# A change to a kernel

A Trainium2 kernel in raw Bass. Each change is traced through the code before it is run; then its result is given, and at the end why.

## The inputs

From the reference program:

~~~python
kernel_name = 'mk_hybrid_d4_jaxref_r8_7088c0'
~~~

The reference program's inputs, by name, type and shape:

~~~text
L0_attn_a_x: float32 [4, 512, 128]
L0_attn_a_c_attn_w: float32 [384, 128]
L0_attn_a_c_attn_b: float32 [384]
L0_attn_a_q2l_w: float32 [32, 8]
L0_attn_a_q2l_b: float32 [32]
L0_attn_a_kv2l_w: float32 [32, 8]
L0_attn_a_kv2l_b: float32 [32]
L0_attn_a_l2o_w: float32 [8, 32]
L0_attn_a_l2o_b: float32 [8]
L0_attn_a_wqk_w: float32 [32, 32]
L0_attn_a_wqk_b: float32 [32]
L0_attn_a_cproj_w: float32 [128, 128]
L0_attn_a_cproj_b: float32 [128]
L0_attn_b_w_qkv: float32 [384, 128]
L0_attn_b_w_fc: float32 [128, 128]
L0_attn_b_b_fc: float32 [128]
L0_attn_b_gamma: float32 [128]
L0_attn_b_beta: float32 [128]
L0_ffn_Wg: float32 [128, 8]
L0_ffn_W1: float32 [8, 128, 176]
L0_ffn_W2: float32 [8, 128, 176]
L0_ffn_W3: float32 [8, 176, 128]
L0_ffn_Ws1: float32 [128, 352]
L0_ffn_Ws2: float32 [128, 352]
L0_ffn_Ws3: float32 [352, 128]
L1_attn_a_norm_w: float32 [128]
L1_attn_a_a: float32 [16, 64, 64]
L1_attn_a_b: float32 [16, 8, 64]
L1_attn_a_c: float32 [16, 64, 8]
L1_attn_a_skip: float32 [16, 8]
L1_attn_a_w_out: float32 [128, 128]
L1_attn_a_b_out: float32 [128]
L1_attn_b_Wqkv: float32 [384, 128]
L1_attn_b_bqkv: float32 [384]
L1_attn_b_Wproj: float32 [128, 128]
L1_attn_b_bproj: float32 [128]
L1_attn_b_scale: float32 []
L1_ffn_router_weight: float32 [16, 128]
L1_ffn_e_bias: float32 [16]
L1_ffn_gate_w: float32 [16, 64, 128]
L1_ffn_up_w: float32 [16, 64, 128]
L1_ffn_down_w: float32 [16, 128, 64]
L1_ffn_sh_gate_w: float32 [128, 128]
L1_ffn_sh_up_w: float32 [128, 128]
L1_ffn_sh_down_w: float32 [128, 128]
L2_attn_a_in_proj_w: float32 [512, 128]
L2_attn_a_conv_w: float32 [256, 4]
L2_attn_a_conv_b: float32 [256]
L2_attn_a_x_proj_w: float32 [96, 256]
L2_attn_a_dt_proj_w: float32 [256, 64]
L2_attn_a_dt_proj_b: float32 [256]
L2_attn_a_A_log: float32 [256, 16]
L2_attn_a_D: float32 [256]
L2_attn_a_out_proj_w: float32 [128, 256]
L2_attn_b_in_proj_w: float32 [512, 128]
L2_attn_b_conv_w: float32 [256, 4]
L2_attn_b_conv_b: float32 [256]
L2_attn_b_x1_proj_w: float32 [40, 256]
L2_attn_b_dt1_proj_w: float32 [256, 8]
L2_attn_b_dt1_proj_b: float32 [256]
L2_attn_b_A1_log: float32 [256, 16]
L2_attn_b_D1: float32 [256]
L2_attn_b_x2_proj_w: float32 [40, 256]
L2_attn_b_dt2_proj_w: float32 [256, 8]
L2_attn_b_dt2_proj_b: float32 [256]
L2_attn_b_A2_log: float32 [256, 16]
L2_attn_b_D2: float32 [256]
L2_attn_b_out_proj_w: float32 [128, 256]
L2_ffn_w1_w: float32 [512, 128]
L2_ffn_w1_s: float32 [512]
L2_ffn_w2_w: float32 [512, 128]
L2_ffn_w2_s: float32 [512]
L2_ffn_h1_w: float32 [512, 512]
L2_ffn_h1_s: float32 [512]
L2_ffn_h2_w: float32 [512, 512]
L2_ffn_h2_s: float32 [512]
L2_ffn_w3_w: float32 [128, 512]
L2_ffn_w3_s: float32 [128]
L3_attn_a_Wq: float32 [256, 128]
L3_attn_a_Wk: float32 [256, 128]
L3_attn_a_Wv: float32 [256, 128]
L3_attn_a_Wo: float32 [128, 256]
L3_attn_b_Wk: float32 [128, 128]
L3_attn_b_Wv: float32 [128, 128]
L3_attn_b_Wr: float32 [128, 128]
L3_attn_b_Wo: float32 [128, 128]
L3_attn_b_time_decay: float32 [128]
L3_attn_b_time_first: float32 [128]
L3_ffn_phi_w: float32 [2048, 128]
L3_ffn_phi_b: float32 [2048]
L3_ffn_expert_w: float32 [64, 128, 128]
L3_ffn_expert_b: float32 [64, 128]
~~~

## The kernel

This version passes the check below. Parts that the changes do not touch are left out, as marked.

~~~python
from contextlib import ExitStack, contextmanager
import numpy as np
import concourse.bass as bass
from concourse import mybir
F32 = mybir.dt.float32
BF16 = mybir.dt.bfloat16
U32 = mybir.dt.uint32
ALU = mybir.AluOpType
ACT = mybir.ActivationFunctionType
AX = mybir.AxisListType
P = 128
BATCH, TIME = 4, 512
TOKENS = BATCH * TIME
CHUNK = 512
CHUNKS = TOKENS // CHUNK
TILES = TOKENS // P
QT = CHUNK // P
# ... lines 18 to 22 left out
        self.count = 0
# ... lines 24 to 29 left out
        def sb(name, shape, dtype=F32):
            return ctx.enter_context(nc.sbuf_tensor(f"{name}_{n}", shape, dtype))
        sems = [nc.alloc_semaphore(f"{name}_{n}") for name in semaphores.split()]
# ... lines 33 to 35 left out
def chunk(tensor, b):
    return tensor[:, bass.ds(b * CHUNK, CHUNK)]
def fixed(tensor, j):
    return tensor[:, j * CHUNK:(j + 1) * CHUNK]
def layernorm(g):
    nc, bank, x, y = g.nc, g.bank, g.resid, g.normed
    with stage(g, "table_there centred squared var_ready logged rstd_ready normed_ready") as (sb, sems):
        table_there, centred, squared, var_ready, logged, rstd_ready, normed_ready = sems
# ... lines 44 to 47 left out
            def _(pe):
                for j in range(CHUNKS):
                    nc.tensor.matmul(bank[j][:, :], g.centre, fixed(x, j), start=True, stop=True).then_inc(centred, 1)
                for j in range(CHUNKS):
                    pe.wait_ge(squared, j + 1)
                    nc.tensor.matmul(bank[4 + j][:, :], g.mean_of, fixed(sq, j), start=True, stop=True).then_inc(var_ready, 1)
            @block.vector
            def _(dve):
                for j in range(CHUNKS):
                    dve.wait_ge(rstd_ready, j + 1)
                    nc.vector.tensor_tensor(fixed(y, j), bank[j][:, :], fixed(rstd, j), ALU.mult).then_inc(normed_ready, 1)
# ... lines 59 to 70 left out
def latent_attention(g):
    nc, bank, w = g.nc, g.bank, g.w["l0a"]
    HEADS, HD, LAT, GROUPS, STEP = 16, 8, 32, 4, 4
# ... lines 74 to 78 left out
    MAXIMA = slice(96, 96 + 2 * STEP)
# ... lines 80 to 92 left out
        rest = sb("a_rest", [P, 2, CHUNK])
# ... lines 94 to 100 left out
        mx = sb("a_mx", [P, QT, 2 * STEP])
# ... lines 102 to 307 left out
            def _(pool):
                nc.gpsimd.memset(wide[:], 0.0).then_inc(cleared, 1)
                pool.wait_ge(cleared, 1)
                nc.gpsimd.memset(pvs[0:64, :, :], 0.0).then_inc(cleared, 1)
                pool.wait_ge(cleared, 2)
                nc.gpsimd.memset(pvs[64:P, :, :], 1.0).then_inc(cleared, 1)
                for half in range(2):
                    pool.wait_ge(cleared, 3 + half)
                    nc.gpsimd.memset(windows(half)[:, :, :, 64:64 + HD], 1.0).then_inc(cleared, 1)
# ... lines 317 to 389 left out
                def divide(half, n):
                    after(dve, y_half, n)
                    dve.wait_ge(half_kept, n + 1)
                    nc.vector.reciprocal(rd[:, :], pvs[64:P, half, :]).then_inc(recip_done, 1)
                    dve.wait_ge(recip_done, n + 1)
                    nc.vector.tensor_tensor(y[64 * half:64 * half + 64, :], pvs[0:64, half, :], rd[:, :], ALU.mult).then_inc(y_half, 1)
# ... lines 396 to 450 left out
    nc, bank = g.nc, g.bank
# ... lines 452 to 473 left out
            def _(act):
                act.wait_ge(logit_ready, 1)
                nc.scalar.activation(scores[:], bank[0][:, 0:TILES * experts].rearrange("p (t e) -> p t e", e=experts),
                                     router.squash).then_inc(score_kept, 1)
                router.scalar(nc, act, step)
                act.wait_ge(turned, 1)
                act.wait_ge(cleared, 2)
                nc.scalar.copy(g.rows[0:experts, :], spread).then_inc(hi_kept, 1)
            @block.gpsimd
            def _(pool):
                nc.gpsimd.memset(g.rows[:, :], 0.0).then_inc(cleared, 1)
                pool.wait_ge(cleared, 1)
                nc.gpsimd.memset(g.rows[96:97, :], 1.0).then_inc(cleared, 1)
# ... lines 487 to 499 left out
def chosen(nc, link, sb, g, name, values, pick, width):
    top = sb(f"{name}_top", [P, TILES, 8])
    at = sb(f"{name}_at", [P, TILES, 8], U32)
# ... lines 503 to 511 left out
    for k in range(pick):
        last = nc.vector.tensor_tensor(hot[k][:], g.iota[:, 0:width].unsqueeze(1).broadcast_to([P, TILES, width]),
# ... lines 514 to 517 left out
    count = [0]
# ... lines 519 to 532 left out
        top, (first, second) = chosen(nc, link, sb, self.g, "r_e", scores, 2, 8)
# ... lines 534 to 564 left out
        total = sb("r_total", [P, TILES])
# ... lines 566 to 577 left out
        _, (g1, g2) = chosen(nc, link, sb, self.g, "r_g", group, 2, 4)
# ... lines 579 to 582 left out
        _, hot = chosen(nc, link, sb, self.g, "r_e", biased, 4, 16)
# ... lines 584 to 592 left out
    nc, bank, w = g.nc, g.bank, g.w[router.pack]
# ... lines 594 to 629 left out
                def _(act):
                    with act.Fori(0, CHUNKS) as b:
                        for m in range(tiles):
                            act.wait_ge(gate_ready, b * tiles + m + 1)
                            if m >= 2:
                                act.wait_ge(product_done, b * tiles + m - 1)
                            nc.scalar.activation(gate[:, m % 2, :], bank[m % 2][:, :], ACT.Silu).then_inc(gated, 1)
# ... lines 637 to 658 left out
    nc, bank, w = g.nc, g.bank, g.w["l0b"]
# ... lines 660 to 668 left out
        mx = sb("p_mx", [P, QT])
        exp = sb("p_exp", [P, CHUNK])
        total = sb("p_total", [P, QT])
        inv = sb("p_inv", [P, QT])
# ... lines 673 to 751 left out
def recurrent_heads(g):
    nc, bank, w = g.nc, g.bank, g.w["l1a"]
    PAIRS, S, BLOCK = 8, 64, 8
    GROUP = PAIRS // 2
    WIDTH = GROUP * BATCH
    TURN = 2 * BLOCK
    TURNS, SPAN = TIME // TURN, 128
# ... lines 759 to 764 left out
        drive, summed, state, rest, last = (drive0, drive1), (summed0, summed1), (state0, state1), (rest0, rest1), (last0, last1)
        at = sb("h_at", [P, PAIRS * P])
        left = sb("h_left", [P, PAIRS * P])
# ... lines 768 to 770 left out
        xt = sb("h_xt", [P, TIME, BATCH])
# ... lines 772 to 859 left out
                def keep(blk, i):
                    for grp in range(2):
                        pool.wait_ge(state[grp], i * TURN + blk * BLOCK + BLOCK + 1)
                    nc.gpsimd.tensor_copy(hist[:, bass.ds(i * TURN + blk * BLOCK, BLOCK), :, :],
                                          ring[:, blk * BLOCK:(blk + 1) * BLOCK, :, 0, :]).then_inc(kept, 1)
# ... lines 865 to 927 left out
    nc, bank, w = g.nc, g.bank, g.w["l1b"]
# ... lines 929 to 955 left out
            def _(act):
                act.wait_ge(g.loaded["l1b"], 16)
                with act.Fori(0, CHUNKS) as b:
                    for i in range(2):
                        act.wait_ge(lowered, b * 2 + i + 1)
                        nc.scalar.activation(e[:, i, :], e[:, i, :], ACT.Exp).then_inc(exp_ready, 1)
                    act.wait_ge(proj_ready, b * 3 + 3)
                    nc.scalar.activation(v[:, :], bank[2][:, :], ACT.Identity, bias=w["bqkv"][:, 2:3]).then_inc(v_kept, 1)
# ... lines 964 to 1001 left out
    nc, bank, w = g.nc, g.bank, g.w["l2f"]
    HID = 4
    with stage(g, "gate_ready gated up_ready h_ready act_ready act_done out_ready resid_done") as (sb, sems):
        gate_ready, gated, up_ready, h_ready, act_ready, act_done, out_ready, resid_done = sems
# ... lines 1006 to 1068 left out
def selective_scan(g, pack, ranks):
    nc, bank, w = g.nc, g.bank, g.w[pack]
    N, TAPS, BR = 16, 4, len(ranks)
    ITEMS = 2 * N
    with stage(g, "decay_ready negated skip_ready cleared in_ready x_kept z_ready tap_done conv_done u_ready dt_ready bc_ready dt_kept "
# ... lines 1074 to 1094 left out
        zero = sb("s_zero", [P, CHUNK], BF16)
# ... lines 1096 to 1101 left out
        log, inv, pos = conv[:, 0, :, :], conv[:, 1, :, :], y
        halves = g.banks[0:2, 0:CHUNK]
        with nc.Block() as block:
# ... lines 1105 to 1162 left out
            def _(act):
# ... lines 1164 to 1167 left out
                with act.Fori(0, CHUNKS) as b:
# ... lines 1169 to 1178 left out
                    for r, rank in enumerate(ranks):
# ... lines 1180 to 1184 left out
                        for half in range(2):
                            act.wait_ge(delta_ready, turn * 2 + half + 1)
                            nc.scalar.activation(mag[:, half, :], bank[half][:, :], ACT.Abs,
                                                 bias=w[f"dtb{r}"][:, half:half + 1]).then_inc(abs_done, 1)
# ... lines 1189 to 1309 left out
def unit_attention(g):
    nc, bank, w = g.nc, g.bank, g.w["l3a"]
    HEADS, HD = 4, 64
    with stage(g, "x_kept proj_ready v_ready lowered exp_ready raised squared ss_ready rooted logged inv_ready unit_ready "
# ... lines 1314 to 1316 left out
        xb = sb("u_xb", [P, CHUNK])
# ... lines 1318 to 1325 left out
        with nc.Block() as block:
            @block.tensor
            def _(pe):
                pe.wait_ge(g.loaded["l3a"], 16)
                pe.wait_ge(ones_set, 1)
                with pe.Fori(0, CHUNKS) as b:
# ... lines 1332 to 1336 left out
                    for t in range(QT):
                        mm = nc.tensor.matmul(bank[4 + t // 2][:, t % 2 * 256:t % 2 * 256 + 256], xb[:, t * P:(t + 1) * P], w["wv"],
                                              start=True, stop=True)
                    mm.then_inc(v_ready, 1)
                    for m in range(4):
                        pe.wait_ge(squared, b * 4 + m + 1)
                        mm = nc.tensor.matmul(bank[m][:, :], g.same64, e[:, m, :], start=True, stop=True)
# ... lines 1344 to 1363 left out
                    for half in range(2):
                        mm = nc.tensor.matmul(bank[5][:, :], w["wo"][:, half * P:(half + 1) * P], y[:, half, :],
# ... lines 1366 to 1391 left out
            def _(pool):
                nc.gpsimd.memset(vw[:, :, :, HD:2 * HD], 1.0).then_inc(ones_set, 1)
            @block.vector
            def _(dve):
                nc.vector.memset(g.mark, 0.0).then_inc(resid_done, 1)
                def weigh(b, h):
                    dve.wait_ge(den_inv, b * HEADS + h + 1)
                    nc.vector.tensor_tensor(y[HD * (h % 2):HD * (h % 2) + HD, h // 2, :], bank[6 + h % 2][0:HD, :], rd[:, h % 2, :],
                                            ALU.mult).then_inc(y_ready, 1)
# ... lines 1401 to 1427 left out
def decayed_sum(g):
    nc, bank, w = g.nc, g.bank, g.w["l3b"]
    with stage(g, "rate_ready decay_ready bonus_ready filled spread first_set proj_ready k_kept gate_ready kv_ready scanned "
# ... lines 1431 to 1435 left out
        keep = sb("w_keep", [P, CHUNK])
# ... lines 1437 to 1441 left out
        with nc.Block() as block:
            @block.tensor
            def _(pe):
                pe.wait_ge(g.loaded["l3b"], 16)
                with pe.Fori(0, CHUNKS) as b:
                    pe.wait_ge(resid_done, b + 1)
                    for m in range(3):
                        nc.tensor.matmul(bank[m][:, :], w["wkvr"][:, m * P:(m + 1) * P], chunk(g.normed, b),
                                         start=True, stop=True).then_inc(proj_ready, 1)
                    pe.wait_ge(y_ready, b + 1)
                    nc.tensor.matmul(bank[3][:, :], w["wo"], y[:, :], start=True, stop=True).then_inc(out_ready, 1)
# ... lines 1453 to 1465 left out
            def _(dve):
# ... lines 1467 to 1471 left out
                nc.vector.tensor_scalar(keep[:, :], keep[:, :], decay[:, :], None, ALU.mult).then_inc(spread, 1)
# ... lines 1473 to 1475 left out
                with dve.Fori(0, CHUNKS) as b:
# ... lines 1477 to 1480 left out
                    nc.vector.tensor_tensor_scan(s[:, 1:1 + CHUNK], keep[:, :], kv[:, :], 0.0, ALU.mult, ALU.add).then_inc(scanned, 1)
                    dve.wait_ge(scanned, b + 1)
                    nc.vector.scalar_tensor_tensor(out=y[:, :], in0=kv[:, :], scalar=bonus[:, :], in1=s[:, 0:CHUNK],
                                                   op0=ALU.mult, op1=ALU.add).then_inc(summed, 1)
                    dve.wait_ge(summed, b + 1)
                    dve.wait_ge(gate_ready, b + 1)
                    nc.vector.tensor_tensor(y[:, :], y[:, :], gate[:, :], ALU.mult).then_inc(y_ready, 1)
                    dve.wait_ge(out_ready, b + 1)
                    nc.vector.tensor_tensor(chunk(g.resid, b), chunk(g.resid, b), bank[3][:, :], ALU.add).then_inc(resid_done, 1)
def soft_experts(g):
    nc, bank, w = g.nc, g.bank, g.w["l3f"]
    SLOTS, EXPERTS, SLOT = 2048, 64, 32
    PARTS, STILES = SLOTS // CHUNK, SLOTS // P
# ... lines 1494 to 1596 stand in the diff
                        dve.wait_ge(hi_kept, c + 1)
                        nc.vector.tensor_tensor(left[:, at], w["phi_b"][:, at], bias[:, at], ALU.subtract).then_inc(rest, 1)
                        dve.wait_ge(rest, c + 1)
                        for r in (32, 64):
                            nc.vector.tensor_copy(bias[r:r + 32, at], left[r:r + 32, at]).then_inc(mid_kept, 1)
                        dve.wait_ge(mid_kept, 2 * c + 2)
# ... lines 1603 to 1638 stand in the diff
                        nc.tensor.matmul(bank[4 + j][:, :], g.mean_of, fixed(sq, j), start=True, stop=True).then_inc(var_ready, 1)
                    for j in range(PARTS):
                        pe.wait_ge(tanh_ready, j + 1)
                        for i in range(4 * j, 4 * j + 4):
                            at = slice(i % 4 * P, (i % 4 + 1) * P)
                            nc.tensor.matmul(bank[j][:, at], w["of_expert"][:, i * P:(i + 1) * P], w["expert_b"], start=True, stop=True)
                            for q in range(4):
                                n = 4 * i + q
                                mm = nc.tensor.matmul(bank[j][SLOT * q:SLOT * (q + 1), at], z[:, n * SLOT:(n + 1) * SLOT],
# ... lines 1648 to 1653 stand in the diff
                        act.wait_ge(centred, j + 1)
                        nc.scalar.activation(fixed(sq, j), fixed(z, j), ACT.Square).then_inc(squared, 1)
                    for j in range(PARTS):
                        act.wait_ge(var_ready, j + 1)
                        nc.scalar.activation(fixed(rstd, j), bank[4 + j][:, :], ACT.Ln, bias=g.eps5).then_inc(logged, 1)
                    for j in range(PARTS):
                        act.wait_ge(logged, j + 1)
                        nc.scalar.activation(fixed(rstd, j), fixed(rstd, j), ACT.Exp, scale=-0.5).then_inc(rstd_ready, 1)
                    for j in range(PARTS):
                        act.wait_ge(scaled, j + 1)
                        nc.scalar.activation(fixed(z, j), fixed(z, j), ACT.Tanh).then_inc(tanh_ready, 1)
                    for j in range(PARTS):
                        act.wait_ge(y_ready, j + 1)
                        nc.scalar.copy(yt[:, 4 * j:4 * j + 4, :].rearrange("p i h -> p (i h)"), bank[j][:, :]).then_inc(y_kept, 1)
# ... lines 1668 to 1674 stand in the diff
                    for j in range(PARTS):
# ... lines 1676 to 1839 stand in the diff
    return m.reshape(-1, P, m.shape[1]).transpose(1, 0, 2).reshape(P, -1)
def blocks(shape, places):
    out = np.zeros(shape, np.float32)
    for r, c, m in places:
        out[r:r + m.shape[0], c:c + m.shape[1]] = m
    return out
def constants():
    eye = np.eye(P, dtype=np.float32)
    k, q = np.meshgrid(np.arange(P), np.arange(P), indexing="ij")
    bf = {"ident": eye, "mask_qk": np.where(q > k, MASKED, 0.0), "mask_kq": np.where(k > q, MASKED, 0.0)}
# ... lines 1850 to 1860 left out
    bf["ones3"] = blocks((P, P), [(r, 0, np.ones((1, P))) for r in (0, 32, 64)])
    f = {"mean_of": np.full((P, P), 1.0 / P), "ident": eye, "ones": np.ones((P, P)),
         "causal": np.concatenate([k <= q, np.ones((P, CHUNK - P))], axis=1), "same8": (k // 8 == q // 8), "same64": (k // 64 == q // 64), "mod32": (k % 32 == q % 32),
# ... lines 1864 to 1869 left out
def rotary():
    inv = (1.0 / 10000.0 ** (np.arange(0, 32, 2, dtype=np.float32) / np.float32(32))).astype(np.float32)
# ... lines 1872 to 1962 left out
        def sb(name, shape, dtype=F32):
            return ctx.enter_context(nc.sbuf_tensor(name, shape, dtype))
        g.resid = sb("resid", [P, TOKENS])
        g.normed = sb("normed", [P, TOKENS])
        g.mark = sb("mark", [P, 1])[:, :]
        g.mark2 = sb("mark2", [P, 2])
        psum = ctx.enter_context(nc.psum_tensor("psum", [P, 8, CHUNK], F32))
        g.bank = [psum[:, i, :] for i in range(8)]
# ... lines 1971 to 1983 left out
        g.ident_bf, g.mask_qk, g.mask_kq, g.ones3 = (cbf[n] for n in ("ident", "mask_qk", "mask_kq", "ones3"))
# ... lines 1985 to 1996 left out
                def _(sp):
                    sp.dma_start(g.resid[:, :], args["x"]).then_inc(x_loaded, 16)
                    sp.dma_start(tensors["c32"], args["c32"]).then_inc(g.loaded["c32"], 16)
                    sp.dma_start(wide[:, :], args["cbf"]).then_inc(table_loaded, 16)
                    sp.wait_ge(x_loaded, 16)
                    sp.wait_ge(g.loaded["c32"], 16)
                @block.vector
                def _(dve):
                    dve.wait_ge(table_loaded, 16)
                    nc.vector.tensor_copy(bf[:, :], wide[:, :]).then_inc(table_cast, 1)
# ... lines 2007 to 2009 left out
                def _(sp):
                    for k in blocks:
                        sp.dma_start(tensors[k], args[k]).then_inc(g.loaded[k], 16)
# ... lines 2013 to 2015 left out
                def _(sp):
                    for k in blocks:
                        sp.wait_ge(g.loaded[k], 16)
# ... lines 2019 to 2021 left out
        for part, blocks in ((slice(0, 1), ("l0a", "l2a", "l3a")), (slice(1, 4), ("l0f", "l0b")),
                             (slice(4, 8), ("l1a", "l1f", "l1b")),
                             (slice(8, 12), ("l2f", "l2b")), (slice(12, 16), ("l3f", "l3b"))):
# ... lines 2025 to 2037 left out
            def _(sp):
                sp.dma_start(args["out"], g.resid[:, :]).then_inc(out_stored, 16)
                sp.wait_ge(out_stored, 16)
# ... lines 2041 to 2075 left out
~~~

## The check

Each version is built for the chip and then run in the instruction-level simulator with its race detector on. The run must end, and the outputs must be finite and agree with the reference within bounds. A version can fail by a data race, a semaphore race, a deadlock, NaN or inf, wrong values, a read of memory that it has not written, or a refusal by the build. The simulator fills memory that was never written with NaN and refuses most reads of bytes that still belong to an earlier tile.

## Change 1, to the kernel above

~~~diff
--- before.py
+++ after.py
@@ -1494,103 +1494,150 @@
     PE_ = CHUNK // SLOT
     LOW, HIGH = -33000.0, 65000.0
     g.count += 1
+    spill = nc.dram_tensor(f"x_spill_{g.count}", (TILES, P, SLOTS), F32).ap()
     with ExitStack() as ctx:
         yt = ctx.enter_context(nc.sbuf_tensor(f"x_yt_{g.count}", [P, STILES, P], F32))
-        with stage(g, "cleared hi_kept rest mid_kept rest2 bias_set x_kept turned xt_kept logit_ready max_ready lowered exp_ready "
-                      "sum_ready inv_ready share_ready added") as (sb, sems):
-            (cleared, hi_kept, rest, mid_kept, rest2, bias_set, x_kept, turned, xt_kept, logit_ready, max_ready, lowered, exp_ready,
-             sum_ready, inv_ready, share_ready, added) = sems
-            zero = sb("x_zero", [P, CHUNK], BF16)
-            xb = sb("x_xb", [P, 2, CHUNK])
-            xt = sb("x_xt", [P, 2, QT, P])
+        with stage(g, "hi_kept rest mid_kept rest2 bias_set turned xt_kept logit_ready max_ready lowered raw_kept exp_ready "
+                      "sum_ready inv_ready share_ready added across_max across_low across_exp across_sum across_inv across_ready "
+                      "flipped flip_kept spilled") as (sb, sems):
+            (hi_kept, rest, mid_kept, rest2, bias_set, turned, xt_kept, logit_ready, max_ready, lowered, raw_kept, exp_ready,
+             sum_ready, inv_ready, share_ready, added, across_max, across_low, across_exp, across_sum, across_inv, across_ready,
+             flipped, flip_kept, spilled) = sems
+            xt = sb("x_xt", [P, TILES, P])
             bias = sb("x_bias", [96, SLOTS], BF16)
-            left = sb("x_left", [96, SLOTS])
-            share = sb("x_share", [P, 4, SLOTS])
-            mx = sb("x_mx", [P, 4, EXPERTS])
-            total = sb("x_total", [P, 4, EXPERTS])
-            TURN = 2 * QT
-            TURNS = TOKENS // P // TURN
-            def part(t, c):
-                return share[:, t % 4, c * CHUNK:(c + 1) * CHUNK]
+            share = sb("x_share", [P, 2, SLOTS])
+            raw = sb("x_raw", [P, 3, SLOTS])
+            flip = sb("x_flip", [P, 2, STILES, P])
+            mx = sb("x_mx", [P, 2, EXPERTS])
+            total = sb("x_total", [P, 2, EXPERTS])
+            mx2 = sb("x_mx2", [P, 2, SLOT])
+            total2 = sb("x_total2", [P, 2, SLOT])
+            left = raw[0:96, 0, :]
+            TURN = bank[7]
+            SUMS = 3
+            def part(n, c):
+                return share[:, n % 2, c * CHUNK:(c + 1) * CHUNK]
             def by_expert(x):
                 return x.rearrange("p (n s) -> p n s", s=SLOT)
+            def by_slot(x):
+                return x.rearrange("p (n s) -> p s n", s=SLOT)
+            def logit(n, c):
+                return bank[(n * PARTS + c) % 3]
             with nc.Block() as block:
                 @block.tensor
                 def _(pe):
                     pe.wait_ge(g.loaded["l3f"], 16)
-                    pe.wait_ge(cleared, 3)
-                    def add_tile(t, n):
-                        pe.wait_ge(share_ready, n + 3)
-                        for c in range(PARTS):
-                            mm = nc.tensor.matmul(bank[4 + c][:, :], xt[:, t // QT % 2, t % QT, :], part(t, c), start=False, stop=True,
-                                                  skip_group_check=True)
-                        mm.then_inc(added, 1)
-                    for c in range(PARTS):
-                        nc.tensor.matmul(bank[4 + c][:, :], g.ident_bf, zero[:, :], start=True, stop=True)
+                    def logits(n, c):
+                        i = n * PARTS + c
+                        if i >= 3:
+                            pe.wait_ge(raw_kept, i - 2)
+                        nc.tensor.matmul(logit(n, c), g.ones3[0:96, :], bias[:, c * CHUNK:(c + 1) * CHUNK], start=True, stop=False)
+                        nc.tensor.matmul(logit(n, c), g.normed[:, n * P:(n + 1) * P], w["phi"][:, c * CHUNK:(c + 1) * CHUNK],
+                                         start=False, stop=True).then_inc(logit_ready, 1)
+                    def add_tile(n, c):
+                        if not 0 <= n < TILES:
+                            return
+                        pe.wait_ge(share_ready, n + 1)
+                        pe.wait_ge(xt_kept, n // QT + 1)
+                        nc.tensor.matmul(bank[SUMS + c], xt[:, n, :], part(n, c), start=(n == 0), stop=(n == TILES - 1),
+                                         skip_group_check=True).then_inc(added, 1)
+                    def flip_part(n, q):
+                        if not 0 <= n < TILES:
+                            return
+                        pe.wait_ge(across_ready, n + 1)
+                        pe.wait_ge(xt_kept, CHUNKS)
+                        if n or q:
+                            pe.wait_ge(flip_kept, n * PARTS + q)
+                        for k in range(QT):
+                            at = (q * QT + k) * P
+                            mm = nc.tensor.transpose(TURN[:, k * P:(k + 1) * P], raw[:, n % 3, at:at + P], g.ident)
+                        mm.then_inc(flipped, 1)
+                    for q in range(CHUNKS):
+                        if q:
+                            pe.wait_ge(xt_kept, q)
+                        for k in range(QT):
+                            at = (q * QT + k) * P
+                            mm = nc.tensor.transpose(TURN[:, k * P:(k + 1) * P], g.normed[:, at:at + P], g.ident)
+                        mm.then_inc(turned, 1)
                     pe.wait_ge(bias_set, PARTS)
-                    with pe.Fori(0, TURNS) as i:
-                        for t in range(TURN):
-                            n = i * TURN + t
-                            half = t // QT
-                            if t % QT == 0:
-                                pe.wait_ge(x_kept, i * 2 + half + 1)
-                            if t % QT == 1:
-                                pe.wait_ge(xt_kept, i * 2 + half + 1)
-                            for c in range(PARTS):
-                                pe.wait_ge(lowered, n * PARTS + c + 1)
-                                nc.tensor.matmul(bank[c][:, :], g.ones3[0:96, :], bias[:, c * CHUNK:(c + 1) * CHUNK],
-                                                 start=True, stop=False)
-                                nc.tensor.matmul(bank[c][:, :], xb[:, half, t % QT * P:(t % QT + 1) * P],
-                                                 w["phi"][:, c * CHUNK:(c + 1) * CHUNK], start=False, stop=True).then_inc(logit_ready, 1)
-                            add_tile((t - 2) % TURN, n - 2)
-                            if t % QT == 0:
-                                pe.wait_ge(lowered, n * PARTS + PARTS + 1)
-                                for q in range(QT):
-                                    mm = nc.tensor.transpose(bank[0][:, q * P:(q + 1) * P], xb[:, half, q * P:(q + 1) * P], g.ident)
-                                mm.then_inc(turned, 1)
-                    for t in (TURN - 2, TURN - 1):
-                        add_tile(t, TOKENS // P - TURN + t)
+                    for n in range(TILES + 2):
+                        if n < TILES:
+                            for c in range(3):
+                                logits(n, c)
+                        flip_part(n - 2, 0)
+                        if n < TILES:
+                            logits(n, 3)
+                        flip_part(n - 2, 1)
+                        add_tile(n - 1, 0)
+                        flip_part(n - 2, 2)
+                        add_tile(n - 1, 1)
+                        flip_part(n - 2, 3)
+                        add_tile(n - 1, 2)
+                        add_tile(n - 1, 3)
                 @block.scalar
                 def _(act):
-                    nc.scalar.copy(xb[:, 0, :], fixed(g.normed, 0)).then_inc(x_kept, 1)
-                    act.wait_ge(cleared, 3)
-                    with act.Fori(0, TURNS) as i:
-                        for t in range(TURN):
-                            half = t // QT
-                            for c in range(PARTS):
-                                act.wait_ge(lowered, (i * TURN + t) * PARTS + PARTS + c + 1)
-                                nc.scalar.activation(part(t, c), part(t, c), ACT.Exp).then_inc(exp_ready, 1)
-                                if t % QT == 0 and c == 0:
-                                    act.wait_ge(turned, i * 2 + half + 1)
-                                    nc.scalar.copy(xt[:, half, :, :].rearrange("p t c -> p (t c)"), bank[0][:, :]).then_inc(xt_kept, 1)
-                            if t % QT == 1:
-                                nc.scalar.copy(xb[:, 1 - half, :], chunk(g.normed, (i * 2 + half + 1) & (CHUNKS - 1))).then_inc(x_kept, 1)
+                    def keep(n, c):
+                        i = n * PARTS + c
+                        act.wait_ge(lowered, i + 1)
+                        if n >= 3 and c == 0:
+                            act.wait_ge(flipped, (n - 2) * PARTS)
+                        nc.scalar.copy(raw[:, n % 3, c * CHUNK:(c + 1) * CHUNK], logit(n, c)).then_inc(raw_kept, 1)
+                    def raise_e(n, c):
+                        nc.scalar.activation(part(n, c), part(n, c), ACT.Exp).then_inc(exp_ready, 1)
+                    def raise_across(n):
+                        if not 0 <= n < TILES:
+                            return
+                        act.wait_ge(across_low, n + 1)
+                        nc.scalar.activation(raw[:, n % 3, :], raw[:, n % 3, :], ACT.Exp).then_inc(across_exp, 1)
+                    def keep_flip(n, q):
+                        if not 0 <= n < TILES:
+                            return
+                        act.wait_ge(flipped, n * PARTS + q + 1)
+                        if n >= 2:
+                            act.wait_ge(spilled, (n - 1) * 16)
+                        nc.scalar.copy(flip[:, n % 2, q * QT:(q + 1) * QT, :].rearrange("p i t -> p (i t)"), TURN).then_inc(flip_kept, 1)
+                    for q in range(CHUNKS):
+                        act.wait_ge(turned, q + 1)
+                        nc.scalar.copy(xt[:, q * QT:(q + 1) * QT, :].rearrange("p t c -> p (t c)"), TURN).then_inc(xt_kept, 1)
+                    for n in range(TILES + 2):
+                        if n < TILES:
+                            keep(n, 0)
+                            raise_e(n, 0)
+                        raise_across(n - 1)
+                        if n < TILES:
+                            keep(n, 1)
+                            raise_e(n, 1)
+                            keep(n, 2)
+                            raise_e(n, 2)
+                        keep_flip(n - 2, 0)
+                        if n < TILES:
+                            keep(n, 3)
+                            raise_e(n, 3)
+                        keep_flip(n - 2, 1)
+                        keep_flip(n - 2, 2)
+                        keep_flip(n - 2, 3)
                 @block.gpsimd
                 def _(pool):
-                    nc.gpsimd.memset(zero[:, :], 0.0).then_inc(cleared, 1)
-                    nc.gpsimd.memset(xt[:, 1, QT - 2:QT, :], 0.0).then_inc(cleared, 1)
-                    nc.gpsimd.memset(share[:, 2:4, :], 1.0).then_inc(cleared, 1)
-                    def divide(t, n):
-                        pool.wait_ge(inv_ready, n + 2)
-                        pool.wait_ge(exp_ready, n * PARTS + 2 * PARTS)
-                        e = by_expert(share[:, t % 4, :])
-                        nc.gpsimd.tensor_tensor(e, e, total[:, t % 4, :].unsqueeze(2).broadcast_to([P, EXPERTS, SLOT]),
-                                                ALU.mult).then_inc(share_ready, 1)
-                    pool.wait_ge(cleared, 3)
-                    with pool.Fori(0, TURNS) as i:
-                        for t in range(TURN):
-                            divide((t - 1) % TURN, i * TURN + t - 1)
-                    divide(TURN - 1, TOKENS // P - 1)
+                    def over_slots(x):
+                        return x.unsqueeze(2).broadcast_to([P, EXPERTS, SLOT])
+                    def over_experts(x):
+                        return x.unsqueeze(1).broadcast_to([P, EXPERTS, SLOT])
+                    for n in range(TILES + 1):
+                        if n >= 1:
+                            e = by_expert(raw[:, (n - 1) % 3, :])
+                            pool.wait_ge(across_inv, n)
+                            nc.gpsimd.tensor_tensor(e, e, over_experts(total2[:, (n - 1) % 2, :]), ALU.mult).then_inc(across_ready, 1)
+                        if n < TILES:
+                            e = by_expert(raw[:, n % 3, :])
+                            pool.wait_ge(across_max, n + 1)
+                            nc.gpsimd.tensor_tensor(e, e, over_experts(mx2[:, n % 2, :]), ALU.subtract).then_inc(across_low, 1)
+                        if n < TILES:
+                            e = by_expert(share[:, n % 2, :])
+                            pool.wait_ge(inv_ready, n + 1)
+                            nc.gpsimd.tensor_tensor(e, e, over_slots(total[:, n % 2, :]), ALU.mult).then_inc(share_ready, 1)
                 @block.vector
                 def _(dve):
                     dve.wait_ge(g.loaded["l3f"], 16)
-                    nc.vector.memset(g.mark, 0.0).then_inc(lowered, PARTS)
-                    dve.wait_ge(lowered, PARTS)
-                    nc.vector.memset(g.mark, 0.0).then_inc(exp_ready, PARTS)
-                    dve.wait_ge(exp_ready, PARTS)
-                    nc.vector.memset(g.mark, 0.0).then_inc(added, 2)
-                    dve.wait_ge(added, 2)
-                    nc.vector.memset(g.mark, 0.0).then_inc(share_ready, 1)
                     for c in range(PARTS):
                         at = slice(c * CHUNK, (c + 1) * CHUNK)
                         nc.vector.tensor_copy(bias[:, at], w["phi_b"][:, at]).then_inc(hi_kept, 1)
@@ -1603,36 +1650,65 @@
                         nc.vector.tensor_tensor(left[64:96, at], left[64:96, at], bias[64:96, at], ALU.subtract).then_inc(rest2, 1)
                         dve.wait_ge(rest2, c + 1)
                         nc.vector.tensor_copy(bias[64:96, at], left[64:96, at]).then_inc(bias_set, 1)
-                    def total_of(t, n):
-                        dve.wait_ge(exp_ready, n * PARTS + 2 * PARTS)
-                        nc.vector.tensor_reduce(total[:, t % 4, :], by_expert(share[:, t % 4, :]), AX.X, ALU.add).then_inc(sum_ready, 1)
-                        dve.wait_ge(sum_ready, n + 2)
-                        nc.vector.reciprocal(total[:, t % 4, :], total[:, t % 4, :]).then_inc(inv_ready, 1)
-                    dve.wait_ge(cleared, 3)
-                    with dve.Fori(0, TURNS) as i:
-                        for t in range(TURN):
-                            n = i * TURN + t
+                    def lower(n, c):
+                        i = n * PARTS + c
+                        m = mx[:, n % 2, c * PE_:(c + 1) * PE_]
+                        dve.wait_ge(logit_ready, i + 1)
+                        nc.vector.tensor_reduce(m, by_expert(logit(n, c)), AX.X, ALU.max).then_inc(max_ready, 1)
+                        if n >= 2 and c == 0:
+                            dve.wait_ge(added, (n - 1) * PARTS)
+                        dve.wait_ge(max_ready, i + 1)
+                        nc.vector.tensor_tensor(by_expert(part(n, c)), by_expert(logit(n, c)),
+                                                m.unsqueeze(2).broadcast_to([P, PE_, SLOT]), ALU.subtract).then_inc(lowered, 1)
+                    def sum_across(n):
+                        dve.wait_ge(across_exp, n + 1)
+                        if n >= 2:
+                            dve.wait_ge(across_ready, n - 1)
+                        nc.vector.tensor_reduce(total2[:, n % 2, :], by_slot(raw[:, n % 3, :]), AX.X, ALU.add).then_inc(across_sum, 1)
+                        dve.wait_ge(across_sum, n + 1)
+                        nc.vector.reciprocal(total2[:, n % 2, :], total2[:, n % 2, :]).then_inc(across_inv, 1)
+                    for n in range(TILES + 1):
+                        if n < TILES:
                             for c in range(PARTS):
-                                m = mx[:, t % 4, c * PE_:(c + 1) * PE_]
-                                dve.wait_ge(logit_ready, n * PARTS + c + 1)
-                                nc.vector.tensor_reduce(m, by_expert(bank[c][:, :]), AX.X, ALU.max).then_inc(max_ready, 1)
-                                if c == 0:
-                                    dve.wait_ge(added, n + 1)
-                                dve.wait_ge(max_ready, n * PARTS + c + 1)
-                                nc.vector.tensor_tensor(by_expert(part(t, c)), by_expert(bank[c][:, :]),
-                                                        m.unsqueeze(2).broadcast_to([P, PE_, SLOT]), ALU.subtract).then_inc(lowered, 1)
-                            total_of((t - 1) % TURN, n - 1)
-                    total_of(TURN - 1, TOKENS // P - 1)
-        with stage(g, "bounded mean_ready centred squared var_ready logged rstd_ready scaled tanh_ready y_ready y_kept") as (sb, sems):
-            bounded, mean_ready, centred, squared, var_ready, logged, rstd_ready, scaled, tanh_ready, y_ready, y_kept = sems
+                                lower(n, c)
+                        if n >= 1:
+                            sum_across(n - 1)
+                        if n < TILES:
+                            dve.wait_ge(raw_kept, (n + 1) * PARTS)
+                            if n >= 2:
+                                dve.wait_ge(across_low, n - 1)
+                            nc.vector.tensor_reduce(mx2[:, n % 2, :], by_slot(raw[:, n % 3, :]), AX.X, ALU.max).then_inc(across_max, 1)
+                        if n < TILES:
+                            dve.wait_ge(exp_ready, (n + 1) * PARTS)
+                            if n >= 2:
+                                dve.wait_ge(share_ready, n - 1)
+                            nc.vector.tensor_reduce(total[:, n % 2, :], by_expert(share[:, n % 2, :]), AX.X, ALU.add).then_inc(sum_ready, 1)
+                            dve.wait_ge(sum_ready, n + 1)
+                            nc.vector.reciprocal(total[:, n % 2, :], total[:, n % 2, :]).then_inc(inv_ready, 1)
+                @block.sync
+                def _(sp):
+                    for n in range(TILES):
+                        sp.wait_ge(flip_kept, (n + 1) * PARTS)
+                        sp.dma_start(spill[n], flip[:, n % 2, :, :].rearrange("p i t -> p (i t)")).then_inc(spilled, 16)
+                    sp.wait_ge(spilled, TILES * 16)
+        with stage(g, "bounded mean_ready centred squared var_ready logged rstd_ready scaled tanh_ready y_ready y_kept "
+                      "fetched0 fetched1 fetched2 weighed resid_done") as (sb, sems):
+            (bounded, mean_ready, centred, squared, var_ready, logged, rstd_ready, scaled, tanh_ready, y_ready, y_kept,
+             fetched0, fetched1, fetched2, weighed, resid_done) = sems
+            UNIT, RING = 2, 3
+            UNITS = TILES // UNIT
+            WIDTH = UNIT * P
+            fetched = (fetched0, fetched1, fetched2)
             z = sb("x_z", [P, SLOTS])
             sq = sb("x_sq", [P, SLOTS])
             rstd = sb("x_rstd", [P, SLOTS])
+            flat = sb("x_flat", [P, RING, UNIT, STILES, P])
+            SUMS = 3
             with nc.Block() as block:
                 @block.tensor
                 def _(pe):
                     for j in range(PARTS):
-                        pe.wait_ge(bounded, j + 1)
+                        pe.wait_ge(bounded, PARTS)
                         nc.tensor.matmul(bank[j][:, :], g.mean_of, fixed(z, j), start=True, stop=True).then_inc(mean_ready, 1)
                     for j in range(PARTS):
                         pe.wait_ge(squared, j + 1)
@@ -1648,6 +1724,17 @@
                                                       w["expert_w"][:, n * P:(n + 1) * P], start=False, stop=True,
                                                       skip_group_check=True)
                         mm.then_inc(y_ready, 1)
+                    pe.wait_ge(logged, PARTS)
+                    for u in range(UNITS):
+                        pe.wait_ge(fetched[u % RING], (u // RING + 1) * 16)
+                        if u >= 4:
+                            pe.wait_ge(resid_done, u - 3)
+                        for i in range(STILES):
+                            if u == 0 and i % 4 == 0:
+                                pe.wait_ge(y_kept, i // 4 + 1)
+                            mm = nc.tensor.matmul(bank[4 + u % 4][:, 0:WIDTH], yt[:, i, :], flat[:, u % RING, :, i, :],
+                                                  start=(i == 0), stop=(i == STILES - 1))
+                        mm.then_inc(weighed, 1)
                 @block.scalar
                 def _(act):
                     for j in range(PARTS):
@@ -1668,7 +1755,7 @@
                 @block.vector
                 def _(dve):
                     for j in range(PARTS):
-                        nc.vector.tensor_scalar(fixed(z, j), bank[4 + j][:, :], LOW, HIGH, ALU.max, ALU.min).then_inc(bounded, 1)
+                        nc.vector.tensor_scalar(fixed(z, j), bank[SUMS + j][:, :], LOW, HIGH, ALU.max, ALU.min).then_inc(bounded, 1)
                     for j in range(PARTS):
                         dve.wait_ge(mean_ready, j + 1)
                         nc.vector.tensor_tensor(fixed(z, j), fixed(z, j), bank[j][:, :], ALU.subtract).then_inc(centred, 1)
@@ -1676,164 +1763,17 @@
                         dve.wait_ge(rstd_ready, j + 1)
                         dve.wait_ge(centred, j + 1)
                         nc.vector.tensor_tensor(fixed(z, j), fixed(z, j), fixed(rstd, j), ALU.mult).then_inc(scaled, 1)
-        with stage(g, "logit_ready kept max_step quarter_kept quarter_max max_spread low_dve low_pool exp_ready partial sum_ready "
-                      "inv_ready share_dve share_pool weighed resid_done") as (sb, sems):
-            (logit_ready, kept, max_step, quarter_kept, quarter_max, max_spread, low_dve, low_pool, exp_ready, partial, sum_ready,
-             inv_ready, share_dve, share_pool, weighed, resid_done) = sems
-            lt = sb("x_lt", [P, 2, STILES, CHUNK])
-            top = sb("x_top", [P, CHUNK])
-            side = sb("x_side", [SLOT, 3, CHUNK])
-            inv = sb("x_inv", [P, CHUNK])
-            acc = sb("x_acc", [P, CHUNK])
-            on_pool = [i for i in range(STILES) if i % 4 == 3]
-            on_dve = [i for i in range(STILES) if i % 4 != 3]
-            ADDED = 12
-            AHEAD = STILES // 2
-            def tile(b, i):
-                if isinstance(b, int):
-                    return lt[:, b % 2, i, :]
-                return lt[:, bass.ds(b & 1, 1), i, :].rearrange("p o t -> p (o t)")
-            def wait_for(eng, i, b, by_dve, by_pool):
-                if i in on_pool:
-                    eng.wait_ge(by_pool, b * len(on_pool) + on_pool.index(i) + 1)
-                else:
-                    eng.wait_ge(by_dve, b * len(on_dve) + on_dve.index(i) + 1)
-            with nc.Block() as block:
-                @block.tensor
-                def _(pe):
-                    def logits(b, i):
-                        if not (isinstance(b, int) and b == 0 and i < 4):
-                            pe.wait_ge(kept, b * STILES + i - 3)
-                        nc.tensor.matmul(bank[i % 4][:, :], w["phi"][:, i * P:(i + 1) * P], chunk(g.normed, b),
-                                         start=True, stop=True).then_inc(logit_ready, 1)
-                    def weigh(b, i):
-                        wait_for(pe, i, b, share_dve, share_pool)
-                        if i == 0 and not (isinstance(b, int) and b == 0):
-                            pe.wait_ge(resid_done, b)
-                        nc.tensor.matmul(bank[5][:, :], yt[:, i, :], tile(b, i), start=(i == 0),
-                                         stop=(i == STILES - 1)).then_inc(weighed, 1)
-                    def sums(b):
-                        for i in range(ADDED, STILES):
-                            pe.wait_ge(exp_ready, b * STILES + i + 1)
-                            if i == ADDED and not (isinstance(b, int) and b == 0):
-                                pe.wait_ge(inv_ready, b)
-                            nc.tensor.matmul(bank[4][:, :], g.mod32, tile(b, i), start=(i == ADDED), stop=False)
-                        pe.wait_ge(partial, b * (ADDED - 1) + ADDED - 1)
-                        nc.tensor.matmul(bank[4][:, :], g.mod32, acc[:, :], start=False, stop=True).then_inc(sum_ready, 1)
-                    for b in range(2):
-                        for i in range(STILES):
-                            logits(b, i)
-                    sums(0)
-                    with pe.Fori(1, CHUNKS - 1) as b:
-                        for i in range(STILES):
-                            weigh(b - 1, i)
-                            logits(b + 1, i)
-                        sums(b)
-                    for i in range(STILES):
-                        weigh(CHUNKS - 2, i)
-                    sums(CHUNKS - 1)
-                    for i in range(STILES):
-                        weigh(CHUNKS - 1, i)
-                @block.scalar
-                def _(act):
-                    def keep(b, i):
-                        act.wait_ge(logit_ready, b * STILES + i + 1)
-                        if not (isinstance(b, int) and b < 2):
-                            act.wait_ge(weighed, (b - 2) * STILES + i + 1)
-                        nc.scalar.activation(tile(b, i), bank[i % 4][:, :], ACT.Identity, bias=w["phi_bc"][:, i:i + 1]).then_inc(kept, 1)
-                    def raise_e(b, i):
-                        wait_for(act, i, b, low_dve, low_pool)
-                        nc.scalar.activation(tile(b, i), tile(b, i), ACT.Exp).then_inc(exp_ready, 1)
-                    def mixed(b):
-                        for i in range(AHEAD):
-                            keep(b + 1, i)
-                        for i in range(AHEAD):
-                            raise_e(b, i)
-                            keep(b + 1, AHEAD + i)
-                        for i in range(AHEAD, STILES):
-                            raise_e(b, i)
-                    for i in range(STILES):
-                        keep(0, i)
-                    mixed(0)
-                    with act.Fori(1, CHUNKS - 1) as b:
-                        mixed(b)
-                    for i in range(STILES):
-                        raise_e(CHUNKS - 1, i)
-                @block.gpsimd
-                def _(pool):
-                    def lower_and_add(b):
-                        pool.wait_ge(max_spread, b * 4 + 4)
-                        for i in on_pool:
-                            nc.gpsimd.tensor_tensor(tile(b, i), tile(b, i), top[:, :], ALU.subtract).then_inc(low_pool, 1)
-                        for i in range(1, ADDED):
-                            pool.wait_ge(exp_ready, b * STILES + i + 1)
-                            if i > 1:
-                                pool.wait_ge(partial, b * (ADDED - 1) + i - 1)
-                            elif not (isinstance(b, int) and b == 0):
-                                pool.wait_ge(sum_ready, b)
-                            nc.gpsimd.tensor_tensor(acc[:, :], tile(b, 0) if i == 1 else acc[:, :], tile(b, i), ALU.add).then_inc(partial, 1)
-                    def divide(b):
-                        pool.wait_ge(inv_ready, b + 1)
-                        for i in on_pool:
-                            nc.gpsimd.tensor_tensor(tile(b, i), tile(b, i), inv[:, :], ALU.mult).then_inc(share_pool, 1)
-                    lower_and_add(0)
-                    for b in range(1, CHUNKS):
-                        divide(b - 1)
-                        lower_and_add(b)
-                    divide(CHUNKS - 1)
-                @block.vector
-                def _(dve):
-                    steps = STILES - 1
-                    def maximum(b):
-                        if not (isinstance(b, int) and b == 0):
-                            dve.wait_ge(low_pool, b * len(on_pool))
-                            dve.wait_ge(low_dve, b * len(on_dve))
-                        for i in range(1, STILES):
-                            dve.wait_ge(kept, b * STILES + i + 1)
-                            if i >= 2:
-                                dve.wait_ge(max_step, b * steps + i - 1)
-                            nc.vector.tensor_tensor(top[:, :], tile(b, 0) if i == 1 else top[:, :], tile(b, i), ALU.max).then_inc(max_step, 1)
-                        dve.wait_ge(max_step, b * steps + steps)
-                        for q in range(3):
-                            nc.vector.tensor_copy(side[:, q, :], top[SLOT * (q + 1):SLOT * (q + 2), :]).then_inc(quarter_kept, 1)
-                        for q in range(3):
-                            dve.wait_ge(quarter_kept, b * 3 + q + 1)
-                            if q >= 1:
-                                dve.wait_ge(quarter_max, b * 3 + q)
-                            nc.vector.tensor_tensor(side[:, 0, :], top[0:SLOT, :] if q == 0 else side[:, 0, :], side[:, q, :],
-                                                    ALU.max).then_inc(quarter_max, 1)
-                        dve.wait_ge(quarter_max, b * 3 + 3)
-                        for q in range(4):
-                            nc.vector.tensor_copy(top[SLOT * q:SLOT * (q + 1), :], side[:, 0, :]).then_inc(max_spread, 1)
-                    def lower(b):
-                        dve.wait_ge(max_spread, b * 4 + 4)
-                        for i in on_dve:
-                            nc.vector.tensor_tensor(tile(b, i), tile(b, i), top[:, :], ALU.subtract).then_inc(low_dve, 1)
-                    def divide(b):
-                        dve.wait_ge(sum_ready, b + 1)
-                        if not (isinstance(b, int) and b == 0):
-                            dve.wait_ge(share_pool, b * len(on_pool))
-                            dve.wait_ge(share_dve, b * len(on_dve))
-                        nc.vector.reciprocal(inv[:, :], bank[4][:, :]).then_inc(inv_ready, 1)
-                        dve.wait_ge(inv_ready, b + 1)
-                        for i in on_dve:
-                            nc.vector.tensor_tensor(tile(b, i), tile(b, i), inv[:, :], ALU.mult).then_inc(share_dve, 1)
-                    def add(b):
-                        dve.wait_ge(weighed, b * STILES + STILES)
-                        nc.vector.tensor_tensor(chunk(g.resid, b), chunk(g.resid, b), bank[5][:, :], ALU.add).then_inc(resid_done, 1)
-                    maximum(0)
-                    lower(0)
-                    maximum(1)
-                    with dve.Fori(1, CHUNKS - 1) as b:
-                        divide(b - 1)
-                        lower(b)
-                        maximum(b + 1)
-                        add(b - 1)
-                    divide(CHUNKS - 2)
-                    lower(CHUNKS - 1)
-                    add(CHUNKS - 2)
-                    divide(CHUNKS - 1)
-                    add(CHUNKS - 1)
+                    for u in range(UNITS):
+                        dve.wait_ge(weighed, u + 1)
+                        at = slice(u * WIDTH, (u + 1) * WIDTH)
+                        nc.vector.tensor_tensor(g.resid[:, at], g.resid[:, at], bank[4 + u % 4][:, 0:WIDTH], ALU.add).then_inc(resid_done, 1)
+                @block.sync
+                def _(sp):
+                    for u in range(UNITS):
+                        if u >= RING:
+                            sp.wait_ge(weighed, u - RING + 1)
+                        sp.dma_start(flat[:, u % RING].rearrange("p u i t -> p u (i t)"),
+                                     spill[u * UNIT:(u + 1) * UNIT].rearrange("u p f -> p u f")).then_inc(fetched[u % RING], 16)
 def columns(v):
     return v.reshape(-1, P).T
 def beside(m):
~~~

### Trace

1. Hunks in order.
- Setup: DRAM `spill` (16, 128, 2048) F32. `xt` holds 16 tiles, `share` 2 slots, `raw` 3, `flip` 2; `mx2` and `total2` are new; `left` aliases `raw[0:96, 0, :]`.
- PE: logits in banks 0-2, sums in banks 3-6, transposes in bank 7, loops unrolled.
- ACT: `keep`, `raise_e`, `raise_across`, `keep_flip`. Pool: three operations per tile. DVE: `lower`, `sum_across`, both maxima and totals. SP: 16 stores on `spilled`.
- Second stage: `flat` ring of 3, `fetched0..2`, `bounded` read from banks 3-6, weighing in banks 4-7.
- The third stage is removed.

2. Space. First stage per partition: yt 8192, xt 8192, bias 4096, share 16384, raw 24576, flip 16384, small tiles 512+512+256+256, total 79360 B. Second: yt 8192, z/sq/rstd 24576, flat 49152, total 81920 B. The removed third stage took yt 8192, lt 65536, top 2048, side 6144, inv 2048, acc 2048, total 86016 B. The peak does not rise.

3. Does the alias `left` collide with `keep(0, 0)`? Bias preparation reads `left` up to `bias_set`. PE waits `bias_set` 4 before any logit, and `keep(0, 0)` waits `lowered` 1, which needs that logit. Ordered.

4. Logit banks. With i = 4n+c, the bank is i % 3. At i = 3, PE waits `raw_kept` 1, i.e. `keep(0, 0)`, which itself waited `lowered` 1, so DVE and ACT are both done with bank 0. At i = 63 the wait is 61, the keep of i = 60. ACT and DVE reads of one bank are also separated by `lowered`. No bank collision.

5. `share`. `lower(2, 0)` waits `added` 4, all four adds of tile 0, before overwriting slot 0; `lower(15, 0)` waits 56, the adds of tile 13. The Pool product waits `inv_ready`, after DVE's sum, which waited `exp_ready`. The adds wait `share_ready` n+1. `mx` slot reuse is behind `exp_ready` of the earlier tile, which implies `lowered`. Closed.

6. `raw`. `keep(3, 0)` waits `flipped` 4, all transposes of tile 0; `keep(15, 0)` waits 52, those of tile 12. Inside a tile the chain is `raw_kept`, `across_max`, `across_low`, `across_exp`, `across_inv`, `across_ready`, `flipped`, each waited by the next user. `mx2` reuse waits `across_low` n-1 (tile n-2), `total2` waits `across_ready` n-1, and `total` waits `share_ready` n-1. All correct.

7. Can the engines block each other? In PE trip n, `flip_part(n-2, 0)` stands before `logits(n, 3)`. It needs `across_ready` n-1, from Pool trip n-1, needing `sum_across(n-2)` in DVE trip n-1, needing `raise_across(n-2)` in ACT trip n-1. That precedes trip n's last logit. `raise_across(n-1)` stands before `keep(n, 1)` and needs Pool's subtraction in trip n-1, whose maximum comes from DVE trip n-1. `flip_part(n-2, 1)` needs `keep_flip(n-2, 0)`, which stands after `keep(n, 2)` and before `keep(n, 3)`; none of these need a later PE item. Trips 16 and 17 drain the flips of 14 and 15. No cycle appears.

8. Bank 7. The initial transposes wait `xt_kept` q, the first flip waits `xt_kept` 4, and later flips wait `flip_kept` 4n+q. The single bank alternates PE and ACT. Sums in banks 3-6 open with `start=(n == 0)`, one group per bank; the Trainium skill's PSUM page describes that as clearing the bits of the bank. No other matmul enters those banks in the stage.

9. `flip` and its store. The writer is
`if n >= 2: act.wait_ge(spilled, (n - 1) * 16)`
and SP does
`sp.wait_ge(flip_kept, (n + 1) * PARTS)` then `sp.dma_start(spill[n], ...).then_inc(spilled, 16)`.
Is the count unambiguous? Take n = 2: ACT wants DMA 0 finished and waits `spilled` 16. DMA 0 is issued after `flip_kept` 4. DMA 1 is issued after `flip_kept` 8, which depends on `keep_flip(1, 3)`. For tile 1 `keep_flip` has no wait on `spilled`, since `n >= 2` is false. SP has no wait on `spilled` in its loop either. So nothing makes DMA 1 start after DMA 0 has completed.

10. Could another chain order them? `keep_flip(1, *)` depends on PE, Pool, DVE and earlier ACT work, none of which waits on `spilled`. Both DMAs may be in flight while ACT waits for 16. The skill's DMA page, under why a DMA increments its semaphore by 16, says that engines finish independently and that with two in-flight DMAs on one semaphore the wait can pass before the earlier one has landed, and that being on one issuing queue gives no FIFO completion. Some of DMA 0's increments plus some of DMA 1's can make 16.

11. A middle trip: `keep_flip(7, 0)` waits 96, meant as DMAs 0-5. DMA 6 was allowed by `flip_kept` 28, which needs only `spilled` 80 through tile 6's wait. DMAs 5 and 6 may overlap and both feed the count. The pattern repeats every trip. The final `spilled` 256 is unambiguous, being the total of all increments. The consequence of an early pass is that ACT overwrites `flip[:, 0]` while DMA 0 still reads it, so a data race hides behind the semaphore one.

12. Second-stage loads. `fetched[u % RING]` is per slot; DMA 3 waits `weighed` 1, and PE gave that only after `fetched0` 16, so each semaphore has one DMA in flight. The contrast with `spilled` is plain.

13. Second-stage banks. All mean matmuls wait `bounded` 4, so writing bank 3 follows its read. Weighing waits `logged` 4 before banks 4-7 and `resid_done` u-3 from u = 4. `yt` is guarded by `y_kept` 1..4 in u = 0. The moving operand `flat[:, u % RING, :, i, :]` is [128, 2, 128] for 256 output columns, a free pattern in one bank; partitions come from dim 0.

14. Values. The old combine summed over i and over partitions equal modulo 32, which is per slot over experts; `by_slot` reduces over n, the same set. The bias now comes from the three-part bf16 split instead of `phi_bc`, close to fp32. `spill` is fully written before the second stage reads it, by the wait for 256.

15. Weighing. Banks, ring counts, values and space hold. The one fault is `spilled`, whose waits at (n-1)*16 can be met by increments of two unordered DMAs. In the usual timing DMA 0 would probably end long before DMA 1 is issued, so the only doubt is whether the detector judges by ordering or by observed times. Judged by ordering, the first ambiguous wait is in `keep_flip(2, 0)`, and a semaphore race is forecast there ahead of the data race on `flip`.

Verdict before the run: it fails with a semaphore race (chance of passing: 23 in 100).

### Result

The version failed with a semaphore race.

~~~text
SemaphoreRace: Activation (I-12821) waits for semaphore $138 spilled_38 >= 16, which can be met by SP (I-13773) (incremented it to 16) and also by SP (I-13775) (incremented it to 32): on hardware the wait may pass after either.
~~~

## Trying a fix

Steps 9 and 10 found this: Activation's wait for `spilled_38` at 16 is the one in `keep_flip(2, 0)`, and SP's I-13773 and I-13775, reaching 16 and 32, are stores 0 and 1. A repair needs one semaphore per `flip` slot, which keeps both stores in flight.

~~~diff
--- before.py
+++ after.py
@@ -1500,8 +1500,9 @@
         with stage(g, "hi_kept rest mid_kept rest2 bias_set turned xt_kept logit_ready max_ready lowered raw_kept exp_ready "
                       "sum_ready inv_ready share_ready added across_max across_low across_exp across_sum across_inv across_ready "
-                      "flipped flip_kept spilled") as (sb, sems):
+                      "flipped flip_kept spilled0 spilled1") as (sb, sems):
             (hi_kept, rest, mid_kept, rest2, bias_set, turned, xt_kept, logit_ready, max_ready, lowered, raw_kept, exp_ready,
              sum_ready, inv_ready, share_ready, added, across_max, across_low, across_exp, across_sum, across_inv, across_ready,
-             flipped, flip_kept, spilled) = sems
+             flipped, flip_kept, spilled0, spilled1) = sems
+            spilled = (spilled0, spilled1)
             xt = sb("x_xt", [P, TILES, P])
             bias = sb("x_bias", [96, SLOTS], BF16)
@@ -1595,5 +1596,5 @@
                         act.wait_ge(flipped, n * PARTS + q + 1)
                         if n >= 2:
-                            act.wait_ge(spilled, (n - 1) * 16)
+                            act.wait_ge(spilled[n % 2], n // 2 * 16)
                         nc.scalar.copy(flip[:, n % 2, q * QT:(q + 1) * QT, :].rearrange("p i t -> p (i t)"), TURN).then_inc(flip_kept, 1)
                     for q in range(CHUNKS):
@@ -1690,6 +1691,7 @@
                     for n in range(TILES):
                         sp.wait_ge(flip_kept, (n + 1) * PARTS)
-                        sp.dma_start(spill[n], flip[:, n % 2, :, :].rearrange("p i t -> p (i t)")).then_inc(spilled, 16)
-                    sp.wait_ge(spilled, TILES * 16)
+                        sp.dma_start(spill[n], flip[:, n % 2, :, :].rearrange("p i t -> p (i t)")).then_inc(spilled[n % 2], 16)
+                    for slot in range(2):
+                        sp.wait_ge(spilled[slot], TILES // 2 * 16)
         with stage(g, "bounded mean_ready centred squared var_ready logged rstd_ready scaled tanh_ready y_ready y_kept "
                       "fetched0 fetched1 fetched2 weighed resid_done") as (sb, sems):
~~~

Store n + 2 shares a semaphore only with its own slot and is issued after `flip_kept` of tile n + 2, whose copies waited for store n. Each wait therefore counts finished stores only: 16 for tiles 2 and 3, 112 for 14 and 15. The two final waits of 128 cover all 16 stores. One more semaphore is allocated, fewer than the removed stage held. The remaining risk is a fault that the first message hid, in the flips, the fetch ring or the values. Chance of passing: 85 in 100.

The patched version passed the check.

The run confirms that with `spilled0` and `spilled1` no ambiguous wait is reported and the outputs agree with the reference; the patched version was not run on a chip. The patch cures the fault. It keeps both slots' stores free to overlap, gives up no part of the change and costs one more semaphore. One semaphore per slot is not the only possible repair: a wait by SP for `spilled` at `n * 16` before store n would also order the increments, but would leave only one store in flight; it was not run. The hunks were tested together only. `fetched` already has one semaphore per slot, and a slot's next load waits for the `weighed` count that follows its last load, so it needs no mending.

## Why change 1 failed

The deciding rule is on the Trainium skill's DMA page: when two DMAs in flight share a semaphore, a wait for the first one's count can pass before that one has landed, because their engines finish independently and one queue gives no completion order. Before the change there was no `flip` and no store to `spill` to protect. A chip can be harmed too: the wait may pass early and ACT may overwrite `flip[:, 0]` while store 0 still reads it. The page reports such early passes on trn2; for this kernel it is not run.

The trace in hindsight. Steps 9 and 10 decided it. Step 11's middle trip recounts correctly: wait 96, `flip_kept` 28, `spilled` 80. Step 15 names the fault; only its doubt rested on a guess, that store 0 would usually end long before store 1 is issued, and no run shows those times. Its open doubt, ordering or observed times, is settled: the checker reports what may happen on hardware.

To carry over. When several DMAs share a semaphore, check for every wait below its final total that each DMA which the wait does not count is ordered after the wait, or after the completion of the DMAs that it counts. If one is ordered after neither, the count does not name which transfer landed. Then give each slot its own semaphore, with that same check, or hold the later DMA back with a wait.
